# Causal relative-bias attention block followed by shared and routed feed-forward layers

A Trainium2 kernel in raw Bass, and a series of changes to it. Each change is traced through the code, then its result is given.

The kernel runs two blocks of five engine programs, ordered by semaphores whose targets grow with the loop index. The first block loops over four batches: the tensor engine transposes `x_in` and forms queries, keys and values from split operands, Pool and DVE cut queries and keys into three bf16 `parts`, and DMAs stack these in `q_st` and `k_st`. For each unit of four heads, ten steps send scores through three PSUM `slots`, ScalarE takes the exponential, and a second matmul accumulates into `o_ps`; the results go to `y_t` and Pool scales them by reciprocal row sums. The second block loops over eight tiles of 512 tokens: projection and residual, normalisation, a gate between two experts, one shared and two expert networks gathered into `y2`, and a second normalisation. The first and last tiles are unrolled so that work for the next tile is issued inside the current one.

## The inputs

The reference program's inputs, by name, type and shape:

~~~text
L0_attn_x: float32 [4, 1024, 256]
L0_attn_W_attn: float32 [768, 256]
L0_attn_b_attn: float32 [768]
L0_attn_W_proj: float32 [256, 256]
L0_attn_b_proj: float32 [256]
L0_attn_rel_emb: float32 [32, 16]
L0_ffn_gate_w: float32 [2, 256]
L0_ffn_w1: float32 [2, 256, 1024]
L0_ffn_b1: float32 [2, 1024]
L0_ffn_w2: float32 [2, 1024, 256]
L0_ffn_b2: float32 [2, 256]
L0_ffn_sw1: float32 [256, 1024]
L0_ffn_sb1: float32 [1024]
L0_ffn_sw2: float32 [1024, 256]
L0_ffn_sb2: float32 [256]
~~~

## The kernel

This version passes the check below.

~~~python
from contextlib import ExitStack
import numpy as np
import concourse.bass as bass
from concourse import mybir
F32 = mybir.dt.float32
F32R = mybir.dt.float32r
BF16 = mybir.dt.bfloat16
ALU = mybir.AluOpType
ACT = mybir.ActivationFunctionType
AX = mybir.AxisListType
P = 128
B, T, C = 4, 1024, 256
H, D = 16, 16
HID = 1024
E = 2
KC = C // P
TT = 512
NB = TT // P
TILES = B * T // TT
TPB = T // TT
HC = HID // P
UH = 4
UNITS = H // UH
KB = T // P
BUCKETS = 32
WIN = 2 * P
NPART = 3
STACK = 2 * NPART * D
GUARD = 3
KROWS = STACK + GUARD
EPS = 1e-5
MASKED = -1.0e30
STEPS = []
for half in range(TPB):
    whole, cut = [], []
    for j in range(KB):
        first = P * j - TT * half
        if first <= 0:
            whole.append((j, 0, TT))
        elif first < TT:
            cut.append((j, first, TT - first))
    STEPS += [(half, [(j, q, w, 0)]) for j, q, w in whole]
    a, b_, c = cut
    STEPS += [(half, [(a[0], a[1], a[2], 0), (c[0], c[1], c[2], a[2])]), (half, [(b_[0], b_[1], b_[2], 0)])]
NSTEP = len(STEPS)
HALF_END = [sum(s[0] <= half for s in STEPS) for half in range(TPB)]
PAIRS = UH // 2
SLOTS = 3
PBUFS = 4
def near(step):
    half, blocks = step
    out = []
    for j, q, w, col in blocks:
        first = TT * half + q - P * j
        if first < WIN:
            out.append((col, min(w, WIN - first), first))
    return out
NEAR_STEPS = [s for s in range(NSTEP) if near(STEPS[s])]
def bucket_rows():
    x = np.arange(3 * P) - P
    rp = np.maximum(x, 0)
    exact = BUCKETS // 2
    with np.errstate(divide="ignore"):
        large = exact + (np.log(rp.astype(np.float32) / np.float32(exact) + np.float32(1e-10))
                         / np.float32(np.log(128 / exact)) * np.float32(BUCKETS - exact)).astype(np.int32)
    bucket = np.where(rp < exact, rp, np.minimum(large, BUCKETS - 1))
    rows = np.zeros((BUCKETS, 3 * P), np.float32)
    rows[bucket, np.arange(3 * P)] += 1
    rows[BUCKETS - 1] -= 1
    return rows
def build(nc, x, w_attn, b_attn, w_proj, b_proj, rel_emb, gate_w, w1, b1, w2, b2, sw1, sb1, sw2, sb2,
          buckets, out):
    ctx = ExitStack()
    with ctx:
        def sem(name):
            return ctx.enter_context(nc.semaphore(name))
        def sb_in(stack, name, shape, dt=F32):
            return stack.enter_context(nc.sbuf_tensor(name, shape, dt))
        def sb(name, shape, dt=F32):
            return sb_in(ctx, name, shape, dt)
        bias_rows = nc.dram_tensor("bias_rows", [P, H, 3 * P], F32, kind="Internal").ap()
        rsum_rows = nc.dram_tensor("rsum_rows", [2, UH, T], F32, kind="Internal").ap()
        x_tiles = x.rearrange("b t c -> (b t) c").rearrange("(n k p) c -> p n k c", k=NB, p=P)
        out_tiles = out.rearrange("b t c -> (b t) c").rearrange("(n k p) c -> p n k c", k=NB, p=P)
        ident = sb("ident", [P, P])
        y_t = sb("y_t", [P, KC, B * T])
        wp_hi = sb("wp_hi", [P, KC, C], F32R)
        wp_lo = sb("wp_lo", [P, KC, C], F32R)
        bp_row = sb("bp_row", [P, C])
        slots = ctx.enter_context(nc.psum_tensor("slots", [P, SLOTS, 2, TT], F32))
        o_ps = ctx.enter_context(nc.psum_tensor("o_ps", [P, 2, TT], F32))
        attn = ExitStack()
        def at(name, shape, dt=F32):
            return sb_in(attn, name, shape, dt)
        wq_hi = at("wq_hi", [P, KC, 3 * C], F32R)
        wq_lo = at("wq_lo", [P, KC, 3 * C], F32R)
        qk_bias = at("qk_bias", [P, 2 * KC])
        bv_row = at("bv_row", [P, C])
        bias_t = at("bias_t", [P, H, WIN])
        x_in = at("x_in", [P, 2, NB, C])
        xt_hi = at("xt_hi", [P, KC, TT], F32R)
        xt_lo = at("xt_lo", [P, KC, TT], F32R)
        qk_f = at("qk_f", [P, 2, TT])
        qk_r = at("qk_r", [P, 2, TT])
        parts = at("parts", [P, 2 * KC, NPART, T], BF16)
        v_sb = at("v_sb", [P, KB, H, 2 * D])
        q_st = at("q_st", [P, 2, UH, T], BF16)
        k_st = at("k_st", [P, 2, UH, T], BF16)
        probs = at("probs", [P, PBUFS, 2, TT])
        o_sb = at("o_sb", [P, 2, TT])
        sums = at("sums", [UH * KB, P])
        rsums = at("rsums", [UH * KB, P])
        rs_row = at("rs_row", [P, T])
        stage_w = at("stage_w", [P, 6 + 2, C])
        attn_top = attn
        ld_w = sem("ld_w"); ld_small = sem("ld_small"); ld_bkt = sem("ld_bkt")
        pool_set = sem("pool_set"); bias_row_ps = sem("bias_row_ps"); bias_row_sb = sem("bias_row_sb")
        bias_row_out = sem("bias_row_out"); bias_t_in = sem("bias_t_in"); bias_t_ok = sem("bias_t_ok")
        wt_ps = sem("wt_ps"); wt_hi = sem("wt_hi"); wt_lo = sem("wt_lo"); qkb_ok = sem("qkb_ok")
        x_ld = [sem("x_ld0"), sem("x_ld1")]
        xt_ps = sem("xt_ps"); xt_h = sem("xt_h"); xt_l = sem("xt_l")
        qk_ps = sem("qk_ps"); qk_ev = sem("qk_ev"); v_ps = sem("v_ps"); v_ev = sem("v_ev")
        part1 = sem("part1"); rem1 = sem("rem1"); part2 = sem("part2"); part3 = sem("part3")
        st_ld = [sem("st_ld0"), sem("st_ld1")]
        s_ps = sem("s_ps"); biased = sem("biased"); exped = sem("exped"); pv_read = sem("pv_read")
        o_ev = sem("o_ev"); passed = sem("passed")
        o_out = [sem("o_out0"), sem("o_out1")]
        sum_in = sem("sum_in"); rsum_ok = sem("rsum_ok"); rs_in = sem("rs_in"); rs_dram = sem("rs_dram"); y_norm = sem("y_norm")
        SU = NSTEP * PAIRS
        SB = SU * UNITS
        ST_DMAS = 12 * UH
        NS = len(NEAR_STEPS) * PAIRS
        A_SLOTS = 4
        def w_of(kc, lo, hi, part):
            return (wq_hi if part == 0 else wq_lo)[:, kc, lo:hi]
        PRODUCTS = [(0, 0), (0, 1), (1, 0)]
        block = attn.enter_context(nc.Block())
        def load_stacks(sp, b, g):
            buf = g % 2
            if g >= 2:
                sp.wait_ge(s_ps, SB * b + SU * (g - 1))
            else:
                sp.wait_ge(s_ps, SB * b)
            for j in range(UH):
                row = (g % 2) * UH * D + j * D
                q_src = parts[row:row + D, g // 2]
                k_src = parts[row:row + D, KC + g // 2]
                for st, src, order in ((q_st, q_src, (0, 0, 0, 1, 1, 2)), (k_st, k_src, (0, 1, 2, 0, 1, 0))):
                    for r, part in enumerate(order):
                        sp.dma_start(st[D * r:D * r + D, buf, j], src[:, part]).then_inc(st_ld[buf], 16)
        def store_y(sp, b, g, half, col):
            u = UNITS * b + g
            sp.wait_ge(o_ev, 2 * u + half + 1)
            if half == 0:
                sp.wait_ge(rsum_ok, u)
            base = (g % 2) * UH * D
            for j in range(UH):
                sp.dma_start(y_t[base + D * j:base + D * j + D, g // 2, bass.ds(col, TT)],
                             o_sb[32 * j:32 * j + D, half, :]).then_inc(o_out[half], 16)
                sp.dma_start(sums[KB * j + NB * half:KB * j + NB * half + NB, :],
                             o_sb[32 * j + D:32 * j + D + 1, half, :].rearrange("o (k q) -> o k q", q=P)
                             ).then_inc(sum_in, 16)
        def spread_sums(sp, b, g):
            u = UNITS * b + g
            sp.wait_ge(rsum_ok, u + 1)
            if g % 2 == 0:
                sp.wait_ge(y_norm, 2 * b + g // 2)
            sp.dma_start(rsum_rows[g % 2].rearrange("j (k q) -> (j k) q", q=P), rsums[:, :]).then_inc(rs_dram, 16)
            sp.wait_ge(rs_dram, 16 * (u + 1))
            base = (g % 2) * UH * D
            for j in range(UH):
                sp.dma_start(rs_row[base + D * j:base + D * j + D, :], rsum_rows[g % 2, j].partition_broadcast(D)
                             ).then_inc(rs_in, 16)
        @block.sync
        def _(sp):
            sp.dma_start(stage_w[:, 0:6, :], w_attn.rearrange("(n p) c -> p n c", p=P)).then_inc(ld_w, 16)
            sp.dma_start(stage_w[:, 6:8, :], w_proj.rearrange("(n p) c -> p n c", p=P)).then_inc(ld_w, 16)
            for t in range(2):
                sp.dma_start(x_in[:, t], x_tiles[:, t]).then_inc(x_ld[t], 16)
            sp.dma_start(rs_row[0:BUCKETS, 0:3 * P], buckets).then_inc(ld_bkt, 16)
            sp.dma_start(rs_row[0:BUCKETS, 512:512 + H], rel_emb).then_inc(ld_bkt, 16)
            sp.dma_start(qk_bias[:, :], b_attn[0:2 * C].rearrange("(n p) -> p n", p=P),
                         allow_slow_non_contiguous=True).then_inc(ld_small, 16)
            sp.dma_start(bv_row[:, :], b_attn[2 * C:3 * C].partition_broadcast(P)).then_inc(ld_small, 16)
            sp.dma_start(bp_row[:, :], b_proj.partition_broadcast(P)).then_inc(ld_small, 16)
            sp.wait_ge(bias_row_sb, 1)
            sp.dma_start(bias_rows.rearrange("p h x -> h p x"),
                         o_sb[0:H, 0, 0:3 * P].unsqueeze(1).to_broadcast([H, P, 3 * P])).then_inc(bias_row_out, 16)
            sp.wait_ge(bias_row_out, 16)
            skew = bass.AP(bias_rows.tensor, P, [[3 * P * H - 1, P], [3 * P, H], [1, WIN]])
            sp.dma_start(bias_t[:, :, :], skew).then_inc(bias_t_in, 16)
            with sp.Fori(0, B) as b:
                nxt_batch = sp.snap(((b + 1) % B) * T)
                y_cols = [sp.snap(b * T + half * TT) for half in range(TPB)]
                for g in range(UNITS):
                    if g == 0:
                        sp.wait_ge(part3, 4 * TPB * (b + 1))
                    load_stacks(sp, b, g)
                    if g == 0:
                        for t in range(TPB):
                            nxt = x.rearrange("b t c -> (b t) c")
                            sp.dma_start(x_in[:, t], nxt[bass.ds(nxt_batch + t * TT, TT)].rearrange("(k p) c -> p k c", p=P)
                                         ).then_inc(x_ld[t], 16)
                    if g >= 1:
                        for half in range(TPB):
                            store_y(sp, b, g - 1, half, y_cols[half])
                        spread_sums(sp, b, g - 1)
                for half in range(TPB):
                    store_y(sp, b, UNITS - 1, half, y_cols[half])
                spread_sums(sp, b, UNITS - 1)
        @block.gpsimd
        def _(pool):
            pool.memset(ident[:, :], 0.0).then_inc(pool_set, 1)
            pool.memset(v_sb[:, :, :, D:2 * D], 1.0).then_inc(pool_set, 1)
            pool.wait_ge(pool_set, 2)
            pool.memset(q_st[STACK:KROWS], 0.0).then_inc(pool_set, 1)
            pool.wait_ge(pool_set, 3)
            pool.memset(k_st[STACK:KROWS], 1.0).then_inc(pool_set, 1)
            pool.wait_ge(pool_set, 4)
            pool.affine_select(out=ident[:, :], in_=ident[:, :], compare_op=ALU.not_equal, fill=1.0, base=0,
                               pattern=[[-1, P]], channel_multiplier=1).then_inc(pool_set, 1)
            pool.wait_ge(bias_t_in, 16)
            pool.affine_select(out=bias_t[:, :, :], in_=bias_t[:, :, :], compare_op=ALU.is_ge, fill=MASKED,
                               base=0, pattern=[[0, H], [1, WIN]], channel_multiplier=-1).then_inc(bias_t_ok, 1)
            with pool.Fori(0, B) as b:
                for t in range(TPB):
                    for c in range(2 * KC):
                        n = 4 * TPB * b + 4 * t + c
                        pool.wait_ge(qk_ev, n + 1)
                        if c == 0 and t == 0:
                            pool.wait_ge(st_ld[1], 16 * ST_DMAS * 2 * b)
                        p1 = parts[:, c, 0, TT * t:TT * t + TT]
                        p2 = parts[:, c, 1, TT * t:TT * t + TT]
                        pool.sem_inc(passed, 1)
                        pool.tensor_copy(p1, qk_f[:, c % 2]).then_inc(part1, 1)
                        pool.wait_ge(rem1, n + 1)
                        pool.sem_inc(passed, 1)
                        pool.tensor_copy(p2, qk_r[:, c % 2]).then_inc(part2, 1)
                for m in range(KC):
                    pool.wait_ge(rs_in, 16 * UH * (UNITS * b + 2 * m + 2))
                    for half in range(2):
                        pool.wait_ge(o_out[half], 16 * UH * (UNITS * b + 2 * m + 2))
                    y = y_t[:, m, bass.ds(b * T, T)]
                    pool.tensor_tensor(y, y, rs_row[:, :], ALU.mult).then_inc(y_norm, 1)
        @block.scalar
        def _(act):
            for n in range(8):
                act.wait_ge(wt_ps, n + 1)
                dst = wq_hi[:, :, P * n:P * n + P] if n < 6 else wp_hi[:, :, P * (n - 6):P * (n - 6) + P]
                nc.scalar.activation(dst, slots[:, n % SLOTS, 0, 0:2 * P].rearrange("p (k o) -> p k o", k=KC),
                                     ACT.Copy).then_inc(wt_hi, 1)
            act.wait_ge(qkb_ok, 1)
            with act.Fori(0, B) as b:
                for t in range(TPB):
                    n = TPB * b + t
                    act.wait_ge(xt_ps, n + 1)
                    act.wait_ge(v_ps, n)
                    nc.scalar.activation(xt_hi[:, :, :], slots[:, (A_SLOTS * t) % SLOTS], ACT.Copy).then_inc(xt_h, 1)
                    for c in range(2 * KC):
                        m = 4 * n + c
                        act.wait_ge(qk_ps, 2 * n + c // 2 + 1)
                        act.wait_ge(part1, m - 1) if (t or c > 1) else act.wait_ge(part1, 4 * TPB * b)
                        act.wait_ge(rem1, m - 1) if (t or c > 1) else act.wait_ge(rem1, 4 * TPB * b)
                        nc.scalar.activation(qk_f[:, c % 2], slots[:, (A_SLOTS * t + 1 + c // 2) % SLOTS, c % 2],
                                             ACT.Identity, bias=qk_bias[:, c:c + 1],
                                             scale=float(D) ** -0.5 if c < KC else 1.0).then_inc(qk_ev, 1)
                for g in range(UNITS):
                    near_seen = 0
                    for s in range(NSTEP):
                        w = sum(x_[2] for x_ in STEPS[s][1])
                        for pair in range(PAIRS):
                            k = SU * g + PAIRS * s + pair
                            n = SB * b + k
                            if s in NEAR_STEPS:
                                act.wait_ge(biased, NS * (UNITS * b + g) + PAIRS * NEAR_STEPS.index(s) + pair + 1)
                            else:
                                act.wait_ge(s_ps, n + 1)
                            if k >= PBUFS:
                                act.wait_ge(pv_read, n - PBUFS + 1)
                            else:
                                act.wait_ge(pv_read, SB * b)
                            nc.scalar.activation(probs[:, k % PBUFS, :, 0:w], slots[:, k % SLOTS, :, 0:w],
                                                 ACT.Exp).then_inc(exped, 1)
        @block.vector
        def _(dve):
            dve.wait_ge(ld_small, 48)
            dve.tensor_scalar(qk_bias[:, 0:KC], qk_bias[:, 0:KC], float(D) ** -0.5, None, ALU.mult).then_inc(qkb_ok, 1)
            dve.wait_ge(bias_row_ps, 1)
            dve.tensor_copy(o_sb[0:H, 0, 0:3 * P], o_ps[0:H, 0, 0:3 * P]).then_inc(bias_row_sb, 1)
            for n in range(8):
                dve.wait_ge(wt_hi, n + 1)
                hi = wq_hi[:, :, P * n:P * n + P] if n < 6 else wp_hi[:, :, P * (n - 6):P * (n - 6) + P]
                lo = wq_lo[:, :, P * n:P * n + P] if n < 6 else wp_lo[:, :, P * (n - 6):P * (n - 6) + P]
                dve.tensor_tensor(lo, slots[:, n % SLOTS, 0, 0:2 * P].rearrange("p (k o) -> p k o", k=KC),
                                  hi.bitcast(F32), ALU.subtract).then_inc(wt_lo, 1)
            dve.wait_ge(bias_row_out, 16)
            dve.wait_ge(pool_set, 5)
            dve.wait_ge(bias_t_ok, 1)
            def evacuate(b, g, half):
                u = UNITS * b + g
                dve.wait_ge(pv_read, SB * b + SU * g + PAIRS * HALF_END[half])
                dve.wait_ge(o_out[half], 16 * UH * u)
                dve.wait_ge(sum_in, 16 * UH * 2 * u)
                dve.tensor_copy(o_sb[:, half], o_ps[:, half]).then_inc(o_ev, 1)
            def invert(b, g):
                u = UNITS * b + g
                dve.wait_ge(sum_in, 16 * UH * 2 * (u + 1))
                dve.wait_ge(rs_in, 16 * UH * u)
                dve.reciprocal(rsums[:, :], sums[:, :]).then_inc(rsum_ok, 1)
            with dve.Fori(0, B) as b:
                for t in range(TPB):
                    n = TPB * b + t
                    dve.wait_ge(xt_h, n + 1)
                    dve.tensor_tensor(xt_lo[:, :, :], slots[:, (A_SLOTS * t) % SLOTS], xt_hi[:, :, :].bitcast(F32),
                                      ALU.subtract).then_inc(xt_l, 1)
                    for c in range(2 * KC):
                        m = 4 * n + c
                        dve.wait_ge(part1, m + 1)
                        dve.wait_ge(part3, m)
                        dve.tensor_tensor(qk_r[:, c % 2], qk_f[:, c % 2], parts[:, c, 0, TT * t:TT * t + TT],
                                          ALU.subtract).then_inc(rem1, 1)
                        dve.wait_ge(part2, m + 1)
                        dve.tensor_tensor(parts[:, c, 2, TT * t:TT * t + TT], qk_r[:, c % 2],
                                          parts[:, c, 1, TT * t:TT * t + TT], ALU.subtract).then_inc(part3, 1)
                    dve.wait_ge(v_ps, n + 1)
                    v_slot = slots[:, (A_SLOTS * t + 3) % SLOTS]
                    dve.tensor_tensor(v_sb[:, NB * t:NB * t + NB, :, 0:D].rearrange("p k h d -> p k h d"),
                                      v_slot.rearrange("p a (k h d) -> p (a k) h d", k=2, d=D),
                                      bv_row[:, :].rearrange("p (h d) -> p h d", d=D).unsqueeze(1).to_broadcast([P, NB, H, D]),
                                      ALU.add).then_inc(v_ev, 1)
                for g in range(UNITS):
                    for s in range(NSTEP):
                        half, blocks = STEPS[s]
                        for pair in range(PAIRS):
                            k = SU * g + PAIRS * s + pair
                            if s not in NEAR_STEPS:
                                continue
                            dve.wait_ge(s_ps, SB * b + k + 1)
                            h0 = UH * g + 2 * pair
                            spans = near(STEPS[s])
                            for i, (col, w, first) in enumerate(spans):
                                tile = slots[:, k % SLOTS, :, col:col + w]
                                ins = dve.tensor_tensor(tile, tile, bias_t[:, h0:h0 + 2, first:first + w], ALU.add)
                            ins.then_inc(biased, 1)
                        if s == 1 and g >= 1:
                            evacuate(b, g - 1, 1)
                        if s == 4 and g >= 1:
                            invert(b, g - 1)
                        if s == 5:
                            evacuate(b, g, 0)
                evacuate(b, UNITS - 1, 1)
                invert(b, UNITS - 1)
        @block.tensor
        def _(pe):
            pe.wait_ge(ld_bkt, 32)
            pe.matmul(o_ps[0:H, 0, 0:3 * P], rs_row[0:BUCKETS, 512:512 + H], rs_row[0:BUCKETS, 0:3 * P],
                      start=True, stop=True).then_inc(bias_row_ps, 1)
            pe.wait_ge(ld_w, 32)
            pe.wait_ge(pool_set, 5)
            for n in range(8):
                if n >= SLOTS:
                    pe.wait_ge(wt_lo, n - SLOTS + 1)
                for kc in range(KC):
                    ins = pe.transpose(slots[:, n % SLOTS, 0, P * kc:P * kc + P], stage_w[:, n, P * kc:P * kc + P], ident[:, :])
                ins.then_inc(wt_ps, 1)
            pe.wait_ge(wt_lo, 8)
            def scores(b, g, s):
                half, blocks = STEPS[s]
                buf = g % 2
                for pair in range(PAIRS):
                    k = SU * g + PAIRS * s + pair
                    if k == 0:
                        pe.wait_ge(v_ev, TPB * (b + 1))
                        pe.wait_ge(qk_ev, 4 * TPB * (b + 1))
                    if k >= SLOTS:
                        pe.wait_ge(exped, SB * b + k - SLOTS + 1)
                    if s == 0 and pair == 0:
                        pe.wait_ge(st_ld[buf], 16 * ST_DMAS * (2 * b + g // 2 + 1))
                    for h in range(2):
                        j2 = 2 * pair + h
                        for j, q, w, col in blocks:
                            q0 = TT * half + q
                            ins = pe.matmul(slots[:, k % SLOTS, h, col:col + w], k_st[0:KROWS, buf, j2, P * j:P * j + P],
                                            q_st[0:KROWS, buf, j2, q0:q0 + w], start=True, stop=True)
                    ins.then_inc(s_ps, 1)
            def outputs(b, g, s):
                half, blocks = STEPS[s]
                k = SU * g + PAIRS * s
                pe.wait_ge(exped, SB * b + k + PAIRS)
                first = s == 0 or STEPS[s - 1][0] != half
                last = s == NSTEP - 1 or STEPS[s + 1][0] != half
                if first:
                    pe.wait_ge(o_ev, 2 * (UNITS * b + g) + half - 1) if (half or g) else pe.wait_ge(o_ev, 2 * UNITS * b)
                for i, (j, q, w, col) in enumerate(blocks):
                    for j2 in range(UH):
                        ins = pe.matmul(o_ps[32 * j2:32 * j2 + 2 * D, half, q:q + w], v_sb[:, j, UH * g + j2, :],
                                        probs[:, (k + j2 // 2) % PBUFS, j2 % 2, col:col + w],
                                        start=first and i == 0, stop=last and i == len(blocks) - 1)
                        if i == len(blocks) - 1 and j2 % 2:
                            ins.then_inc(pv_read, 1)
            with pe.Fori(0, B) as b:
                for t in range(TPB):
                    n = TPB * b + t
                    at_ = A_SLOTS * t
                    pe.wait_ge(x_ld[t], 16 * (b + 1))
                    if t == 0:
                        pe.wait_ge(exped, SB * b)
                    else:
                        pe.wait_ge(qk_ev, 4 * (n - 1) + 2)
                    for kc in range(KC):
                        for k in range(NB):
                            ins = pe.transpose(slots[:, at_ % SLOTS, kc, P * k:P * k + P],
                                               x_in[:, t, k, P * kc:P * kc + P], ident[:, :])
                    ins.then_inc(xt_ps, 1)
                    pe.wait_ge(xt_l, n + 1)
                    for c in range(2 * KC):
                        if c % 2 == 0 and t:
                            pe.wait_ge(qk_ev, 4 * n) if c == 0 else pe.wait_ge(v_ev, n)
                        for i, (a, w) in enumerate(PRODUCTS):
                            for kc in range(KC):
                                ins = pe.matmul(slots[:, (at_ + 1 + c // 2) % SLOTS, c % 2], w_of(kc, P * c, P * c + P, w),
                                                (xt_hi if a == 0 else xt_lo)[:, kc, :],
                                                start=(i == 0 and kc == 0), stop=(i == 2 and kc == KC - 1))
                        if c % 2:
                            ins.then_inc(qk_ps, 1)
                    pe.wait_ge(xt_l, n + 1)
                    for k in range(NB):
                        for i, (a, w) in enumerate(PRODUCTS):
                            for kc in range(KC):
                                ins = pe.matmul(slots[:, (at_ + 3) % SLOTS, k // 2, C * (k % 2):C * (k % 2) + C],
                                                (xt_hi if a == 0 else xt_lo)[:, kc, P * k:P * k + P],
                                                w_of(kc, 2 * C, 3 * C, w),
                                                start=(i == 0 and kc == 0), stop=(i == 2 and kc == KC - 1))
                    ins.then_inc(v_ps, 1)
                for g in range(UNITS):
                    for s in range(NSTEP + 1):
                        if s < NSTEP:
                            scores(b, g, s)
                        if s >= 1:
                            outputs(b, g, s - 1)
        attn.close()
        feed_forward(nc, ctx, slots, o_ps, ident, y_t, wp_hi, wp_lo, bp_row, x_tiles, out_tiles,
                     gate_w, (sw1, w1), (sb1, b1), (sw2, w2), (sb2, b2))
def feed_forward(nc, ctx, slots, o_ps, ident, y_t, wp_hi, wp_lo, bp_row, x_tiles, out_tiles,
                 gate_w, w1s, b1s, w2s, b2s):
    def sb(name, shape, dt=F32):
        return ctx.enter_context(nc.sbuf_tensor(name, shape, dt))
    def sem(name):
        return ctx.enter_context(nc.semaphore(name))
    M = 1 + E
    NQ = M * HC
    w1_d = [w1s[0]] + [w1s[1][e] for e in range(E)]
    w2_d = [w2s[0]] + [w2s[1][e] for e in range(E)]
    b1_d = [b1s[0]] + [b1s[1][e] for e in range(E)]
    b2_d = [b2s[0]] + [b2s[1][e] for e in range(E)]
    w1_hi = sb("w1_hi", [P, M, KC, HID], F32R); w1_lo = sb("w1_lo", [P, M, KC, HID], F32R)
    w2_hi = sb("w2_hi", [P, M, HC, C], F32R); w2_lo = sb("w2_lo", [P, M, HC, C], F32R)
    stage = sb("stage", [P, 2, HID])
    b1_c = sb("b1_c", [P, M, HC])
    rb_hi = sb("rb_hi", [P, E, HC], F32R); rb_lo = sb("rb_lo", [P, E, HC], F32R)
    rb_f = sb("rb_f", [P, E, HC])
    b2_r = sb("b2_r", [P, M, C])
    base0 = sb("base0", [P, C])
    dbase = sb("dbase", [P, C])
    gate_r = sb("gate_r", [P, E, C])
    junk = sb("junk", [P, C]); x1k = sb("x1k", [P, NB, C]); eps_c = sb("eps_c", [P, 1])
    x_sb = sb("x_sb", [P, NB, C])
    yh = sb("yh", [P, KC, TT], F32R); yl = sb("yl", [P, KC, TT], F32R)
    x1 = sb("x1", [P, NB, C])
    xt_hi = sb("x1t_hi", [P, KC, TT], F32R); xt_lo = sb("x1t_lo", [P, KC, TT], F32R)
    base = sb("base", [P, NB, C]); y2 = sb("y2", [P, NB, C]); o_out = sb("o_out", [P, NB, C])
    h_f = sb("h_f", [P, 2, TT]); h_hi = sb("h_hi", [P, 3, TT], F32R); h_lo = sb("h_lo", [P, 3, TT], F32R)
    stats = sb("stats", [P, NB, 6]); mv = sb("mv", [P, NB, 2]); sd = sb("sd", [P, NB]); rstd = sb("rstd", [P, NB])
    stats2 = sb("stats2", [P, NB, 6]); mv2 = sb("mv2", [P, NB, 2]); sd2 = sb("sd2", [P, NB]); rstd2 = sb("rstd2", [P, NB])
    score = sb("score", [P, E, NB]); of1 = sb("of1", [P, NB])
    mask = sb("mask", [P, E, NB])
    ld_stage = [sem("ld_stage0"), sem("ld_stage1")]
    ld_row = sem("ld_row"); w_hi_ok = sem("w_hi_ok"); w_lo_ok = sem("w_lo_ok"); rb_ok = sem("rb_ok"); rbh_ok = sem("rbh_ok")
    rbl_ok = sem("rbl_ok"); const_ps = sem("const_ps"); const_ok = sem("const_ok")
    x_ld2 = sem("x_ld2"); yh_ok = sem("yh_ok"); yl_ok = sem("yl_ok"); xb_ok = sem("xb_ok"); proj_ps = sem("proj_ps")
    r_ok = sem("r_ok"); st_ok = sem("st_ok"); mv_ok = sem("mv_ok"); sd_ok = sem("sd_ok"); rstd_ok = sem("rstd_ok")
    x1_ok = sem("x1_ok"); xt_ps2 = sem("xt_ps2"); xh_ok = sem("xh_ok"); xl_ok = sem("xl_ok")
    eps_ok = sem("eps_ok"); passed = sem("passed_2"); sum_ok = sem("sum_ok"); mask_ok = sem("mask_ok"); score_ok = sem("score_ok"); m_ok = sem("m_ok"); x1k_ok = sem("x1k_ok"); base_ok = sem("base_ok")
    l1_ps = sem("l1_ps"); hf_ok = sem("hf_ok"); hh_ok = sem("hh_ok"); hl_ok = sem("hl_ok"); l2_done = sem("l2_done")
    acc_ok = sem("acc_ok"); st2_ok = sem("st2_ok"); mv2_ok = sem("mv2_ok"); sd2_ok = sem("sd2_ok")
    rstd2_ok = sem("rstd2_ok"); o_ok = sem("o_ok"); stored = sem("stored")
    NW = M * 4
    PRODUCTS = [(0, 0), (0, 1), (1, 0)]
    l1_bank = [slots[:, 0, 0], slots[:, 0, 1]]
    acc_bank = [slots[:, 2, 0, 0:C], slots[:, 2, 1, 0:C], o_ps[:, 0, 0:C], o_ps[:, 1, 0:C]]
    two_banks = slots[:, 1]
    def piece(n, part):
        m, k = n // 4, n % 4
        if k < 2:
            return (w1_hi, w1_lo)[part][:, m, k, :]
        return (w2_hi, w2_lo)[part][:, m, NB * (k - 2):NB * (k - 2) + NB, :].rearrange("p k c -> p (k c)")
    LAST = TILES - 1
    LN1_AT, T_AT, LN2_AT, PROJ_AT = 11, NQ - 3, 4, 8
    def tiles(eng, body):
        body(0, False, True)
        with eng.Fori(1, LAST) as t:
            body(t, True, True)
        body(LAST, True, False)
    with nc.Block() as block:
        @block.sync
        def _(sp):
            for n in range(NW):
                m, k = n // 4, n % 4
                if n >= 2:
                    sp.wait_ge(w_lo_ok, n - 1)
                if k < 2:
                    sp.dma_start(stage[:, n % 2, :], w1_d[m][P * k:P * k + P, :]).then_inc(ld_stage[n % 2], 16)
                else:
                    src = w2_d[m][TT * (k - 2):TT * (k - 2) + TT, :].rearrange("(k p) c -> p k c", p=P)
                    sp.dma_start(stage[:, n % 2, :].rearrange("p (k c) -> p k c", c=C), src).then_inc(ld_stage[n % 2], 16)
                if n == 1:
                    for i in range(M):
                        sp.dma_start(b1_c[:, i, :], b1_d[i].rearrange("(k p) -> p k", p=P),
                                     allow_slow_non_contiguous=True).then_inc(ld_row, 16)
                        sp.dma_start(b2_r[:, i, :], b2_d[i].partition_broadcast(P)).then_inc(ld_row, 16)
                    for e in range(E):
                        sp.dma_start(gate_r[:, e, :], gate_w[e].partition_broadcast(P)).then_inc(ld_row, 16)
                    sp.dma_start(x_sb[:, :, :], x_tiles[:, 0]).then_inc(x_ld2, 16)
            def load_x(t):
                sp.wait_ge(r_ok, t)
                sp.dma_start(x_sb[:, :, :], at_tile(x_tiles, t)).then_inc(x_ld2, 16)
            def store(t):
                sp.wait_ge(o_ok, NB * (t + 1))
                sp.dma_start(at_tile(out_tiles, t), o_out[:, :, :]).then_inc(stored, 16)
            def body(t, before, after):
                if after:
                    load_x(t + 1)
                if before:
                    store(t - 1)
            tiles(sp, body)
            store(LAST)
            sp.wait_ge(stored, 16 * TILES)
        @block.gpsimd
        def _(pool):
            def prepare(t):
                pool.wait_ge(x_ld2, 16 * (t + 1))
                pool.tensor_tensor(x_sb[:, :, :], x_sb[:, :, :], bp_row[:, :].unsqueeze(1).to_broadcast([P, NB, C]),
                                   ALU.add).then_inc(xb_ok, 1)
                pool.wait_ge(yh_ok, t + 1)
                pool.tensor_tensor(yl[:, :, :], y_t[:, :, token(t)], yh[:, :, :].bitcast(F32), ALU.subtract).then_inc(yl_ok, 1)
                pool.wait_ge(x1_ok, NB * (t + 1))
                pool.wait_ge(base_ok, NB * t)
                pool.wait_ge(const_ok, 1)
                pool.tensor_tensor(x1k[:, :, :], x1[:, :, :], base0[:, :].unsqueeze(1).to_broadcast([P, NB, C]),
                                   ALU.add).then_inc(x1k_ok, 1)
            prepare(0)
            def body(t, before, after):
                if after:
                    prepare(t + 1)
            tiles(pool, body)
        @block.scalar
        def _(act):
            for n in range(NW):
                act.wait_ge(ld_stage[n % 2], 16 * (n // 2 + 1))
                nc.scalar.activation(piece(n, 0), stage[:, n % 2, :], ACT.Copy).then_inc(w_hi_ok, 1)
                if n == 1:
                    act.wait_ge(ld_row, 16 * (2 * M + E))
                    nc.scalar.activation(rb_f[:, :, :], b1_c[:, 1:M, :], ACT.Relu).then_inc(rb_ok, 1)
                    act.wait_ge(rb_ok, 1)
                    nc.scalar.activation(rb_hi[:, :, :], rb_f[:, :, :], ACT.Copy).then_inc(rbh_ok, 1)
            def high_y(t):
                act.wait_ge(proj_ps, t)
                nc.scalar.activation(yh[:, :, :], y_t[:, :, token(t)], ACT.Copy).then_inc(yh_ok, 1)
            def root1(t):
                act.wait_ge(mv_ok, NB * (t + 1))
                nc.scalar.activation(sd[:, :], mv[:, :, 1], ACT.Sqrt, bias=eps_c[:, 0:1]).then_inc(sd_ok, 1)
            def high_x1(t):
                act.wait_ge(xt_ps2, t + 1)
                act.wait_ge(l1_ps, NQ * t)
                nc.scalar.activation(xt_hi[:, :, :], two_banks, ACT.Copy).then_inc(xh_ok, 1)
            def root2(t):
                act.wait_ge(mv2_ok, NB * (t + 1))
                nc.scalar.activation(sd2[:, :], mv2[:, :, 1], ACT.Sqrt, bias=eps_c[:, 0:1]).then_inc(sd2_ok, 1)
            act.wait_ge(eps_ok, 1)
            high_y(0)
            root1(0)
            high_x1(0)
            def body(t, before, after):
                for q in range(NQ):
                    n = NQ * t + q
                    act.wait_ge(l1_ps, n + 1)
                    if q >= 2 or before:
                        act.wait_ge(hl_ok, n - 1)
                    nc.scalar.activation(h_f[:, q % 2], l1_bank[q % 2], ACT.Relu,
                                         bias=b1_c[:, q // HC, q % HC:q % HC + 1]).then_inc(hf_ok, 1)
                    act.wait_ge(hf_ok, n + 1)
                    if q >= 3 or before:
                        act.wait_ge(l2_done, n - 2)
                    nc.scalar.activation(h_hi[:, q % 3], h_f[:, q % 2], ACT.Copy).then_inc(hh_ok, 1)
                    if q == LN2_AT and before:
                        root2(t - 1)
                    if q == PROJ_AT - 4 and after:
                        high_y(t + 1)
                    if q == LN1_AT + 1 and after:
                        root1(t + 1)
                if after:
                    high_x1(t + 1)
            tiles(act, body)
            root2(LAST)
        @block.vector
        def _(dve):
            dve.memset(eps_c[:, :], EPS).then_inc(eps_ok, 1)
            for n in range(NW):
                dve.wait_ge(w_hi_ok, n + 1)
                dve.tensor_tensor(piece(n, 1), stage[:, n % 2, :], piece(n, 0).bitcast(F32), ALU.subtract).then_inc(w_lo_ok, 1)
                if n == 1:
                    dve.wait_ge(rbh_ok, 1)
                    dve.tensor_tensor(rb_lo[:, :, :], rb_f[:, :, :], rb_hi[:, :, :].bitcast(F32), ALU.subtract).then_inc(rbl_ok, 1)
            dve.tensor_tensor(base0[:, :], b2_r[:, 0], b2_r[:, 1], ALU.add).then_inc(sum_ok, 1)
            dve.wait_ge(sum_ok, 1)
            dve.tensor_tensor(base0[:, :], base0[:, :], b2_r[:, 2], ALU.add).then_inc(sum_ok, 1)
            dve.wait_ge(sum_ok, 2)
            dve.wait_ge(const_ps, 1)
            dve.tensor_copy(junk[:, :], slots[:, 0, 1, 0:C]).then_inc(sum_ok, 1)
            dve.wait_ge(sum_ok, 3)
            dve.tensor_tensor(dbase[:, :], slots[:, 0, 0, 0:C], junk[:, :], ALU.subtract).then_inc(sum_ok, 1)
            dve.wait_ge(sum_ok, 4)
            dve.tensor_tensor(base0[:, :], base0[:, :], junk[:, :], ALU.add).then_inc(const_ok, 1)
            def norm1(t):
                dve.wait_ge(proj_ps, t + 1)
                dve.wait_ge(xb_ok, t + 1)
                if not (isinstance(t, int) and t == 0):
                    dve.wait_ge(x1k_ok, t)
                    dve.wait_ge(xt_ps2, t)
                dve.tensor_tensor(x1[:, :, :], two_banks.rearrange("p a (k c) -> p (a k) c", c=C), x_sb[:, :, :],
                                  ALU.add).then_inc(r_ok, 1)
                dve.wait_ge(r_ok, t + 1)
                for k in range(NB):
                    dve.bn_stats(stats[:, k], x1[:, k]).then_inc(st_ok, 1)
                dve.wait_ge(st_ok, NB * (t + 1))
                dve.sem_inc(passed, 1)
                for k in range(NB):
                    dve.bn_aggr(mv[:, k], stats[:, k]).then_inc(mv_ok, 1)
            def norm1_end(t):
                dve.wait_ge(sd_ok, t + 1)
                dve.reciprocal(rstd[:, :], sd[:, :]).then_inc(rstd_ok, 1)
                dve.wait_ge(rstd_ok, t + 1)
                for k in range(NB):
                    dve.tensor_scalar(x1[:, k], x1[:, k], mv[:, k, 0:1], rstd[:, k:k + 1], ALU.subtract, ALU.mult
                                      ).then_inc(x1_ok, 1)
            def gate(t):
                dve.wait_ge(x1_ok, NB * (t + 1))
                for e in range(E):
                    for k in range(NB):
                        n = E * NB * t + NB * e + k
                        dve.wait_ge(score_ok, n)
                        dve.tensor_tensor_reduce(junk[:, :], x1[:, k], gate_r[:, e], 1.0, 0.0, ALU.mult, ALU.add,
                                                 score[:, e, k:k + 1]).then_inc(score_ok, 1)
                dve.wait_ge(score_ok, E * NB * (t + 1))
                dve.tensor_tensor(of1[:, :], score[:, 1], score[:, 0], ALU.is_gt).then_inc(m_ok, 1)
                dve.wait_ge(m_ok, t + 1)
                dve.wait_ge(x1k_ok, t + 1)
                for k in range(NB):
                    dve.scalar_tensor_tensor(base[:, k], dbase[:, :], of1[:, k:k + 1], x1k[:, k], ALU.mult, ALU.add
                                             ).then_inc(base_ok, 1)
            def take_mask(t):
                dve.wait_ge(m_ok, t + 1)
                dve.wait_ge(acc_ok, NB * M * t)
                dve.tensor_copy(mask[:, 1], of1[:, :]).then_inc(mask_ok, 1)
                dve.tensor_scalar(mask[:, 0], of1[:, :], -1.0, 1.0, ALU.mult, ALU.add).then_inc(mask_ok, 1)
                dve.wait_ge(mask_ok, E * (t + 1))
            def low_x1(t):
                dve.wait_ge(xh_ok, t + 1)
                dve.tensor_tensor(xt_lo[:, :, :], two_banks, xt_hi[:, :, :].bitcast(F32), ALU.subtract).then_inc(xl_ok, 1)
            def gather(t, m):
                for k in range(NB):
                    n = NB * M * t + NB * m + k
                    dve.wait_ge(l2_done, NQ * t + HC * (m + 1))
                    if m == 0:
                        dve.wait_ge(base_ok, NB * (t + 1))
                        dve.tensor_tensor(y2[:, k], acc_bank[k], base[:, k], ALU.add).then_inc(acc_ok, 1)
                    else:
                        dve.wait_ge(acc_ok, n - NB + 1)
                        dve.scalar_tensor_tensor(y2[:, k], acc_bank[k], mask[:, m - 1, k:k + 1], y2[:, k], ALU.mult, ALU.add
                                                 ).then_inc(acc_ok, 1)
            def norm2(t):
                dve.wait_ge(acc_ok, NB * M * (t + 1))
                for k in range(NB):
                    dve.bn_stats(stats2[:, k], y2[:, k]).then_inc(st2_ok, 1)
                dve.wait_ge(st2_ok, NB * (t + 1))
                dve.sem_inc(passed, 1)
                for k in range(NB):
                    dve.bn_aggr(mv2[:, k], stats2[:, k]).then_inc(mv2_ok, 1)
            def norm2_end(t):
                dve.wait_ge(sd2_ok, t + 1)
                dve.reciprocal(rstd2[:, :], sd2[:, :]).then_inc(rstd2_ok, 1)
                dve.wait_ge(rstd2_ok, t + 1)
                dve.wait_ge(stored, 16 * t)
                for k in range(NB):
                    dve.tensor_scalar(o_out[:, k], y2[:, k], mv2[:, k, 0:1], rstd2[:, k:k + 1], ALU.subtract, ALU.mult
                                      ).then_inc(o_ok, 1)
            norm1(0)
            norm1_end(0)
            gate(0)
            low_x1(0)
            def body(t, before, after):
                if before:
                    gather(t - 1, M - 1)
                take_mask(t)
                for q in range(NQ):
                    n = NQ * t + q
                    dve.wait_ge(hh_ok, n + 1)
                    dve.tensor_tensor(h_lo[:, q % 3], h_f[:, q % 2], h_hi[:, q % 3].bitcast(F32), ALU.subtract).then_inc(hl_ok, 1)
                    if before and q == LN2_AT - 2:
                        norm2(t - 1)
                    if before and q == LN2_AT + 1:
                        norm2_end(t - 1)
                    if q in (HC + 1, 2 * HC + 1):
                        gather(t, q // HC - 1)
                    if after and q == LN1_AT:
                        norm1(t + 1)
                    if after and q == LN1_AT + 2:
                        norm1_end(t + 1)
                    if after and q == LN1_AT + 3:
                        gate(t + 1)
                if after:
                    low_x1(t + 1)
            tiles(dve, body)
            gather(LAST, M - 1)
            norm2(LAST)
            norm2_end(LAST)
        @block.tensor
        def _(pe):
            pe.wait_ge(rbl_ok, 1)
            pe.wait_ge(w_lo_ok, NW)
            for e in range(E):
                for k in range(HC):
                    for i, (a, w) in enumerate(PRODUCTS):
                        ins = pe.matmul(slots[:, 0, e, 0:C],
                                        (rb_hi, rb_lo)[a][:, e, k:k + 1].to_broadcast([P, P]),
                                        (w2_hi, w2_lo)[w][:, 1 + e, k, :],
                                        start=(k == 0 and i == 0), stop=(k == HC - 1 and i == 2))
            ins.then_inc(const_ps, 1)
            def project(t):
                pe.wait_ge(yl_ok, t + 1)
                if not (isinstance(t, int) and t == 0):
                    pe.wait_ge(xl_ok, t)
                for k in range(NB):
                    for i, (a, w) in enumerate(PRODUCTS):
                        for kc in range(KC):
                            ins = pe.matmul(slots[:, 1, k // 2, C * (k % 2):C * (k % 2) + C],
                                            (yh, yl)[a][:, kc, P * k:P * k + P], (wp_hi, wp_lo)[w][:, kc, :],
                                            start=(i == 0 and kc == 0), stop=(i == 2 and kc == KC - 1))
                ins.then_inc(proj_ps, 1)
            def turn(t):
                pe.wait_ge(x1_ok, NB * (t + 1))
                for kc in range(KC):
                    for k in range(NB):
                        ins = pe.transpose(slots[:, 1, kc, P * k:P * k + P], x1[:, k, P * kc:P * kc + P], ident[:, :])
                ins.then_inc(xt_ps2, 1)
            def hidden(t, q, before):
                m, hc = q // HC, q % HC
                n = NQ * t + q
                if q == 0:
                    pe.wait_ge(xl_ok, t + 1)
                if q >= 2 or before:
                    pe.wait_ge(hf_ok, n - 1)
                for i, (a, w) in enumerate(PRODUCTS):
                    for kc in range(KC):
                        ins = pe.matmul(l1_bank[q % 2], (w1_hi, w1_lo)[w][:, m, kc, P * hc:P * hc + P],
                                        (xt_hi, xt_lo)[a][:, kc, :],
                                        start=(i == 0 and kc == 0), stop=(i == 2 and kc == KC - 1))
                ins.then_inc(l1_ps, 1)
            def output(t, q, before):
                m, hc = q // HC, q % HC
                n = NQ * t + q
                pe.wait_ge(hl_ok, n + 1)
                for k in range(NB):
                    if hc == 0 and (m or before):
                        pe.wait_ge(acc_ok, NB * M * t + NB * (m - 1) + k + 1)
                    for i, (a, w) in enumerate(PRODUCTS):
                        ins = pe.matmul(acc_bank[k], (h_hi, h_lo)[a][:, q % 3, P * k:P * k + P],
                                        (w2_hi, w2_lo)[w][:, m, hc, :],
                                        start=(hc == 0 and i == 0), stop=(hc == HC - 1 and i == 2))
                ins.then_inc(l2_done, 1)
            project(0)
            turn(0)
            def body(t, before, after):
                hidden(t, 0, before)
                hidden(t, 1, before)
                for q in range(NQ):
                    if q + 2 < NQ:
                        hidden(t, q + 2, before)
                    if after and q == PROJ_AT:
                        project(t + 1)
                    if after and q == NQ - 2:
                        turn(t + 1)
                    output(t, q, before)
            tiles(pe, body)
def token(t):
    return bass.ds(t * TT, TT)
def at_tile(dram, t):
    return dram[:, bass.ds(t, 1)].rearrange("p n k c -> p (n k) c")
_INS = ['L0_attn_x', 'L0_attn_W_attn', 'L0_attn_b_attn', 'L0_attn_W_proj', 'L0_attn_b_proj', 'L0_attn_rel_emb',
        'L0_ffn_gate_w', 'L0_ffn_w1', 'L0_ffn_b1', 'L0_ffn_w2', 'L0_ffn_b2', 'L0_ffn_sw1', 'L0_ffn_sb1',
        'L0_ffn_sw2', 'L0_ffn_sb2']
def kernel(**inputs):
    from concourse import bacc
    from concourse.bass_utils import run_bass_kernel_spmd
    nc = bacc.Bacc("TRN2", target_bir_lowering=False, num_devices=1)
    arrays, args = {}, []
    for name in _INS:
        arrays[name] = np.ascontiguousarray(inputs[name])
        args.append(nc.dram_tensor(name, arrays[name].shape, F32, kind="ExternalInput").ap())
    arrays["buckets"] = bucket_rows()
    args.append(nc.dram_tensor("buckets", arrays["buckets"].shape, F32, kind="ExternalInput").ap())
    args.append(nc.dram_tensor("out", (B, T, C), F32, kind="ExternalOutput").ap())
    build(nc, *args)
    return run_bass_kernel_spmd(nc, [arrays], core_ids=[0]).results[0]["out"]
~~~

## The check

Each version is built for the chip and then run in the instruction-level simulator with its race detector on. The run must end, and the outputs must be finite and agree with the reference within bounds. A version can fail by a data race (a PSUM bank conflict among them), a semaphore race, a deadlock, NaN or inf, wrong values, a read of memory that it has not written, or a refusal by the build. The simulator fills memory that was never written with NaN and refuses most reads of bytes that still belong to an earlier tile.

## Change 1, to the kernel above

~~~diff
--- before.py
+++ after.py
@@ -139,8 +139,6 @@
             buf = g % 2
             if g >= 2:
                 sp.wait_ge(s_ps, SB * b + SU * (g - 1))
-            else:
-                sp.wait_ge(s_ps, SB * b)
             for j in range(UH):
                 row = (g % 2) * UH * D + j * D
                 q_src = parts[row:row + D, g // 2]
@@ -155,7 +153,7 @@
                 sp.wait_ge(rsum_ok, u)
             base = (g % 2) * UH * D
             for j in range(UH):
-                sp.dma_start(y_t[base + D * j:base + D * j + D, g // 2, bass.ds(col, TT)],
+                sp.dma_start(y_t[base + D * j:base + D * j + D, g // 2, bass.ds(b * T + half * TT, TT)],
                              o_sb[32 * j:32 * j + D, half, :]).then_inc(o_out[half], 16)
                 sp.dma_start(sums[KB * j + NB * half:KB * j + NB * half + NB, :],
                              o_sb[32 * j + D:32 * j + D + 1, half, :].rearrange("o (k q) -> o k q", q=P)
~~~

The change drops the `s_ps` wait that `load_stacks` makes for `g` below 2, and computes the `y_t` column in `store_y` from `b` and `half` instead of using `col`. Two things are to be checked: whether every score matmul of the previous batch has read `q_st` and `k_st` before `load_stacks` overwrites them, and whether `b * T + half * TT` addresses the columns held in `y_cols[half]`.

`load_stacks(sp, b, 0)` writes slot 0 of `q_st` and `k_st`, last read by the score matmuls of unit 2 of the preceding batch. `g == 1` writes slot 1, last read by those of unit 3. Near the end of every batch the sync queue calls `store_y(sp, b, UNITS - 1, half, y_cols[half])`, and for `half` 1 this waits for `o_ev` at `2 * (4 * b + 3) + 2`, eight per batch.

The eighth increment comes from `evacuate(b, UNITS - 1, 1)`, which waits for 80 `pv_read` per batch. The last `outputs` waits for 80 `exped`, and the last exponential waits, through `biased`, for 80 `s_ps`. All score matmuls of a batch have therefore finished before the queue enters the next one. At `b = 0` the dropped target was 0.

`y_cols[half]` is the snapped value of `b * T + half * TT`, and the new text is that expression over the same loop value `b`. The largest start is 3584, and 512 columns end at 4096, the width `B * T` of `y_t`. Both places hold.

Verdict: it passes the check.

Result: the version passed the check.

## Change 2, to the kernel above

~~~diff
--- before.py
+++ after.py
@@ -139,8 +139,6 @@
             buf = g % 2
             if g >= 2:
                 sp.wait_ge(s_ps, SB * b + SU * (g - 1))
-            else:
-                sp.wait_ge(s_ps, SB * b)
             for j in range(UH):
                 row = (g % 2) * UH * D + j * D
                 q_src = parts[row:row + D, g // 2]
@@ -632,9 +630,9 @@
                 dve.wait_ge(r_ok, t + 1)
                 for k in range(NB):
                     dve.bn_stats(stats[:, k], x1[:, k]).then_inc(st_ok, 1)
-                dve.wait_ge(st_ok, NB * (t + 1))
-                dve.sem_inc(passed, 1)
-                for k in range(NB):
+                for k in range(NB):
+                    dve.wait_ge(st_ok, NB * t + k + 1)
+                    dve.wait_ge(eps_ok, 1)
                     dve.bn_aggr(mv[:, k], stats[:, k]).then_inc(mv_ok, 1)
             def norm1_end(t):
                 dve.wait_ge(sd_ok, t + 1)
@@ -682,9 +680,9 @@
                 dve.wait_ge(acc_ok, NB * M * (t + 1))
                 for k in range(NB):
                     dve.bn_stats(stats2[:, k], y2[:, k]).then_inc(st2_ok, 1)
-                dve.wait_ge(st2_ok, NB * (t + 1))
-                dve.sem_inc(passed, 1)
-                for k in range(NB):
+                for k in range(NB):
+                    dve.wait_ge(st2_ok, NB * t + k + 1)
+                    dve.wait_ge(eps_ok, 1)
                     dve.bn_aggr(mv2[:, k], stats2[:, k]).then_inc(mv2_ok, 1)
             def norm2_end(t):
                 dve.wait_ge(sd2_ok, t + 1)
~~~

The change drops the `s_ps` wait for `g` below 2 in `load_stacks`, and gives each `bn_aggr` its own statistics wait plus an `eps_ok` wait in place of `sem_inc(passed, 1)`. Two things are to be checked: whether `q_st` and `k_st` are overwritten only after the previous batch's score matmuls have read them, and whether each per-`k` count proves that slice of `stats` or `stats2` written.

Slots 0 and 1 of `q_st` and `k_st` are last read in a batch by the scores of units 2 and 3. The sync queue's last `store_y` of that batch waits for the `o_ev` of `evacuate(b, UNITS - 1, 1)`. That evacuation needs 80 `pv_read` per batch, the matmuls behind them need 80 `exped`, and the exponentials need all 80 `s_ps`, directly or through `biased`. This queue has passed that point before it issues either early `load_stacks` of the next batch, so the overwrite follows every read.

In `norm1`, only the four `bn_stats` of a tile raise `st_ok`, in the order `k` = 0 to 3. The Trainium skill's page "PSUM — Partial Sum Buffer" calls the VectorE queue strict FIFO, so count `4 * t + k + 1` includes the write of `stats[:, k]`. `norm2` counts `st2_ok` the same way for `stats2`. At `k` = 3 the target equals the old `NB * (t + 1)`. `eps_ok` is raised by DVE's opening `memset`, which waits for nothing, and no line waits for the dropped `passed`.

Verdict: it passes the check.

Result: the version passed the check.

## Change 3, to the kernel above

This one passes the check and is taken as given; later changes start from it.

~~~diff
--- before.py
+++ after.py
@@ -199,7 +199,8 @@
                     if g == 0:
                         for t in range(TPB):
                             nxt = x.rearrange("b t c -> (b t) c")
-                            sp.dma_start(x_in[:, t], nxt[bass.ds(nxt_batch + t * TT, TT)].rearrange("(k p) c -> p k c", p=P)
+                            row = ((b + 1) % B) * T + t * TT
+                            sp.dma_start(x_in[:, t], nxt[bass.ds(row, TT)].rearrange("(k p) c -> p k c", p=P)
                                          ).then_inc(x_ld[t], 16)
                     if g >= 1:
                         for half in range(TPB):
~~~

## Change 4, on top of change 3

~~~diff
--- before.py
+++ after.py
@@ -123,7 +123,7 @@
         part1 = sem("part1"); rem1 = sem("rem1"); part2 = sem("part2"); part3 = sem("part3")
         st_ld = [sem("st_ld0"), sem("st_ld1")]
         s_ps = sem("s_ps"); biased = sem("biased"); exped = sem("exped"); pv_read = sem("pv_read")
-        o_ev = sem("o_ev"); passed = sem("passed")
+        o_ev = sem("o_ev")
         o_out = [sem("o_out0"), sem("o_out1")]
         sum_in = sem("sum_in"); rsum_ok = sem("rsum_ok"); rs_in = sem("rs_in"); rs_dram = sem("rs_dram"); y_norm = sem("y_norm")
         SU = NSTEP * PAIRS
@@ -148,14 +148,14 @@
                 for st, src, order in ((q_st, q_src, (0, 0, 0, 1, 1, 2)), (k_st, k_src, (0, 1, 2, 0, 1, 0))):
                     for r, part in enumerate(order):
                         sp.dma_start(st[D * r:D * r + D, buf, j], src[:, part]).then_inc(st_ld[buf], 16)
-        def store_y(sp, b, g, half, col):
+        def store_y(sp, b, g, half):
             u = UNITS * b + g
             sp.wait_ge(o_ev, 2 * u + half + 1)
             if half == 0:
                 sp.wait_ge(rsum_ok, u)
             base = (g % 2) * UH * D
             for j in range(UH):
-                sp.dma_start(y_t[base + D * j:base + D * j + D, g // 2, bass.ds(col, TT)],
+                sp.dma_start(y_t[base + D * j:base + D * j + D, g // 2, bass.ds(b * T + half * TT, TT)],
                              o_sb[32 * j:32 * j + D, half, :]).then_inc(o_out[half], 16)
                 sp.dma_start(sums[KB * j + NB * half:KB * j + NB * half + NB, :],
                              o_sb[32 * j + D:32 * j + D + 1, half, :].rearrange("o (k q) -> o k q", q=P)
@@ -190,8 +190,6 @@
             skew = bass.AP(bias_rows.tensor, P, [[3 * P * H - 1, P], [3 * P, H], [1, WIN]])
             sp.dma_start(bias_t[:, :, :], skew).then_inc(bias_t_in, 16)
             with sp.Fori(0, B) as b:
-                nxt_batch = sp.snap(((b + 1) % B) * T)
-                y_cols = [sp.snap(b * T + half * TT) for half in range(TPB)]
                 for g in range(UNITS):
                     if g == 0:
                         sp.wait_ge(part3, 4 * TPB * (b + 1))
@@ -204,10 +202,10 @@
                                          ).then_inc(x_ld[t], 16)
                     if g >= 1:
                         for half in range(TPB):
-                            store_y(sp, b, g - 1, half, y_cols[half])
+                            store_y(sp, b, g - 1, half)
                         spread_sums(sp, b, g - 1)
                 for half in range(TPB):
-                    store_y(sp, b, UNITS - 1, half, y_cols[half])
+                    store_y(sp, b, UNITS - 1, half)
                 spread_sums(sp, b, UNITS - 1)
         @block.gpsimd
         def _(pool):
@@ -232,10 +230,8 @@
                             pool.wait_ge(st_ld[1], 16 * ST_DMAS * 2 * b)
                         p1 = parts[:, c, 0, TT * t:TT * t + TT]
                         p2 = parts[:, c, 1, TT * t:TT * t + TT]
-                        pool.sem_inc(passed, 1)
                         pool.tensor_copy(p1, qk_f[:, c % 2]).then_inc(part1, 1)
                         pool.wait_ge(rem1, n + 1)
-                        pool.sem_inc(passed, 1)
                         pool.tensor_copy(p2, qk_r[:, c % 2]).then_inc(part2, 1)
                 for m in range(KC):
                     pool.wait_ge(rs_in, 16 * UH * (UNITS * b + 2 * m + 2))
@@ -481,7 +477,7 @@
     x_ld2 = sem("x_ld2"); yh_ok = sem("yh_ok"); yl_ok = sem("yl_ok"); xb_ok = sem("xb_ok"); proj_ps = sem("proj_ps")
     r_ok = sem("r_ok"); st_ok = sem("st_ok"); mv_ok = sem("mv_ok"); sd_ok = sem("sd_ok"); rstd_ok = sem("rstd_ok")
     x1_ok = sem("x1_ok"); xt_ps2 = sem("xt_ps2"); xh_ok = sem("xh_ok"); xl_ok = sem("xl_ok")
-    eps_ok = sem("eps_ok"); passed = sem("passed_2"); sum_ok = sem("sum_ok"); mask_ok = sem("mask_ok"); score_ok = sem("score_ok"); m_ok = sem("m_ok"); x1k_ok = sem("x1k_ok"); base_ok = sem("base_ok")
+    eps_ok = sem("eps_ok"); sum_ok = sem("sum_ok"); mask_ok = sem("mask_ok"); score_ok = sem("score_ok"); m_ok = sem("m_ok"); x1k_ok = sem("x1k_ok"); base_ok = sem("base_ok")
     l1_ps = sem("l1_ps"); hf_ok = sem("hf_ok"); hh_ok = sem("hh_ok"); hl_ok = sem("hl_ok"); l2_done = sem("l2_done")
     acc_ok = sem("acc_ok"); st2_ok = sem("st2_ok"); mv2_ok = sem("mv2_ok"); sd2_ok = sem("sd2_ok")
     rstd2_ok = sem("rstd2_ok"); o_ok = sem("o_ok"); stored = sem("stored")
@@ -633,9 +629,8 @@
                 dve.wait_ge(r_ok, t + 1)
                 for k in range(NB):
                     dve.bn_stats(stats[:, k], x1[:, k]).then_inc(st_ok, 1)
-                dve.wait_ge(st_ok, NB * (t + 1))
-                dve.sem_inc(passed, 1)
-                for k in range(NB):
+                for k in range(NB):
+                    dve.wait_ge(st_ok, NB * t + k + 1)
                     dve.bn_aggr(mv[:, k], stats[:, k]).then_inc(mv_ok, 1)
             def norm1_end(t):
                 dve.wait_ge(sd_ok, t + 1)
@@ -661,7 +656,6 @@
                                              ).then_inc(base_ok, 1)
             def take_mask(t):
                 dve.wait_ge(m_ok, t + 1)
-                dve.wait_ge(acc_ok, NB * M * t)
                 dve.tensor_copy(mask[:, 1], of1[:, :]).then_inc(mask_ok, 1)
                 dve.tensor_scalar(mask[:, 0], of1[:, :], -1.0, 1.0, ALU.mult, ALU.add).then_inc(mask_ok, 1)
                 dve.wait_ge(mask_ok, E * (t + 1))
@@ -683,9 +677,8 @@
                 dve.wait_ge(acc_ok, NB * M * (t + 1))
                 for k in range(NB):
                     dve.bn_stats(stats2[:, k], y2[:, k]).then_inc(st2_ok, 1)
-                dve.wait_ge(st2_ok, NB * (t + 1))
-                dve.sem_inc(passed, 1)
-                for k in range(NB):
+                for k in range(NB):
+                    dve.wait_ge(st2_ok, NB * t + k + 1)
                     dve.bn_aggr(mv2[:, k], stats2[:, k]).then_inc(mv2_ok, 1)
             def norm2_end(t):
                 dve.wait_ge(sd2_ok, t + 1)
~~~

The change removes both `passed` semaphores and their increments, makes `bn_aggr` wait per slice, computes `y_t` columns inline, and drops the `acc_ok` wait in `take_mask`. Two things are to be checked: whether `gather(t - 1, M - 1)` has finished reading `mask` before `take_mask` overwrites it, and whether each `bn_aggr` reads a slice of `stats` or `stats2` that its wait proves complete.

`gather(t - 1, M - 1)` opens `body(t)`: its four `scalar_tensor_tensor` instructions read `mask[:, 1, k:k + 1]` and raise `acc_ok` from `12 * (t - 1) + 8` to `12 * t`. Next on the same queue, `take_mask(t)` writes all of `mask[:, 1]` with `tensor_copy`, and the one wait left in `take_mask` ahead of that copy is `m_ok` at `t + 1`. That count was made by `gate(t)`, issued at `q` = 14 of the preceding body, before this gather. The gather's own waits ask for `acc_ok` up to `12 * (t - 1) + 8`, which covers the reads of `mask[:, 0]` by `gather(t - 1, 1)` and none of this gather's reads of `mask[:, 1]`. The Trainium skill's page "VectorE: DVE Perf Modes" calls the spacing of Vector ops a start-to-start gap, not a data-visibility fence, so queue position does not stand in for a wait.

Each `bn_aggr` waits for `NB * t + k + 1`, and the strict-FIFO queue raises that count with slice `k`, so this place holds.

At `t` = 1 the copy into `mask[:, 1]` is therefore unordered against the gather's reads, starting with `k` = 0: a data race on `mask`.

Verdict: it fails with a data race.

Result: the version failed with a data race.

~~~text
RaceCondition: Single-core race (core 0)
WRITE(mask) without proper synchronization with prior op READ(mask) which is DVE instruction #552, but this WRITE is only synchronized with DVE instructions through #550.
Prior Instruction I-3592 : DVE TensorScalarPtr wait:S[acc_ok]>=R[DVE_tmp_3589] out=[dt.float32@y2_set:[[1024, 128], [1, 256]]] in=[dt.float32@slots_set+2048:[[3072, 128], [1, 256]], dt.float32@mask_set+4:[[8, 128], [1, 1]], dt.float32@y2_set:[[1024, 128], [1, 256]]] op0=AluOpType.mult reverse0=False op1=AluOpType.add reverse1=False apply_transpose=False is_tensor_scalar_addr=False is_scalar_tensor_tensor=True is_tensor_tensor_scan=False negate_second_output=False  update:S[acc_ok]++1
[cut]
~~~
